# A change to a kernel

A Trainium2 kernel in Tile. Each change is traced through the code before it is run; then its result is given, and at the end why.

## The inputs

From the reference program:

~~~python
kernel_name = 'mk_xattn_seq_d2_seqx_r2_eb1a96'
~~~

The reference program's inputs, by name, type and shape:

~~~text
x: float32 [4, 1024, 1024]
ctx_2048: float32 [4, 64, 1024]
mask_Bx1xSxS2_ff0: float32 [4, 1, 1024, 64]
mask_BxS2_bf1: bool [4, 64]
L0_xattn_Wq: float32 [1024, 1024]
L0_xattn_bq: float32 [1024]
L0_xattn_Wk: float32 [1024, 256]
L0_xattn_bk: float32 [256]
L0_xattn_Wv: float32 [1024, 256]
L0_xattn_bv: float32 [256]
L0_xattn_Wo: float32 [1024, 1024]
L0_xattn_bo: float32 [1024]
L0_xattn_gamma: float32 [1024]
L0_xattn_beta: float32 [1024]
L1_xattn_Wq: float32 [1024, 1024]
L1_xattn_Wk: float32 [1024, 1024]
L1_xattn_Wv: float32 [1024, 1024]
L1_xattn_Wo: float32 [1024, 1024]
L1_xattn_ln_gamma: float32 [1024]
L1_xattn_ln_beta: float32 [1024]
L1_xattn_gate: float32 [1]
~~~

## The kernel

This version passes the check below.

~~~python
from contextlib import ExitStack
import concourse.bass as bass
import concourse.tile as tile
from concourse import mybir
from concourse.masks import make_identity
from concourse._compat import with_exitstack
F32 = mybir.dt.float32
U8 = mybir.dt.uint8
AF = mybir.ActivationFunctionType
ALU = mybir.AluOpType
AX = mybir.AxisListType
P = 128
H = 1024
KC = H // P
HK = KC // 2
HW = H // 2
B = 4
L = 1024
S = 64
NTOK = B * L
SUB = 8
TB = SUB * P
HT = TB // 2
NSUB = NTOK // P
NBLK = NTOK // TB
NPAIR = NSUB // 2
Q = 32
NQ = P // Q
QW = H // NQ
PPB = NPAIR // B
HEADS0 = 32
BY_HEAD = 16
SCALE0 = 1.0 / 32.0**0.5
SCALE1 = 64.0**-0.5
EPS0 = 1e-6
EPS1 = 1e-5
MASKED = -3.0e38
LEAST_MAX = -1.0e38
@with_exitstack
def tile_two_cross_attentions(
    ctx: ExitStack,
    tc: tile.TileContext,
    x: bass.AP,
    cx: bass.AP,
    mask0: bass.AP,
    mask1: bass.AP,
    wq0: bass.AP,
    bq0: bass.AP,
    wk0: bass.AP,
    bk0: bass.AP,
    wv0: bass.AP,
    bv0: bass.AP,
    wo0: bass.AP,
    bo0: bass.AP,
    gamma0: bass.AP,
    beta0: bass.AP,
    wq1: bass.AP,
    wk1: bass.AP,
    wv1: bass.AP,
    wo1: bass.AP,
    gamma1: bass.AP,
    beta1: bass.AP,
    gate: bass.AP,
    y: bass.AP,
):
    nc = tc.nc
    def sub_ap(t):
        return slice(t * P, (t + 1) * P)
    const = ctx.enter_context(tc.tile_pool(name="const", bufs=1))
    dram = ctx.enter_context(tc.tile_pool(name="dram", bufs=1, space=bass.MemoryType.DRAM))
    wpool = ctx.enter_context(tc.tile_pool(name="weights", bufs=7))
    small = ctx.enter_context(tc.tile_pool(name="small", bufs=4))
    ps_wx = ctx.enter_context(tc.tile_pool(name="ps_wx", bufs=4, space=bass.MemoryType.PSUM))
    ps_one = ctx.enter_context(tc.tile_pool(name="ps_one", bufs=2, space=bass.MemoryType.PSUM))
    ps_big = ctx.enter_context(tc.tile_pool(name="ps_big", bufs=1, space=bass.MemoryType.PSUM))
    def big():
        return ps_big.tile([P, 1024], F32, tag="big", name="big")
    def one():
        return ps_one.tile([P, 512], F32, tag="one", name="one")
    def wx():
        return ps_wx.tile([P, 512], F32, tag="wx", name="wx")
    x1 = [dram.tile([2 * P, H], F32, tag=f"x1_{t}", name=f"x1_{t}") for t in range(NPAIR)]
    p0 = [dram.tile([P, 2048], F32, tag=f"p0_{t}", name=f"p0_{t}") for t in range(NSUB)]
    p1 = [dram.tile([2 * P, H], F32, tag=f"p1_{t}", name=f"p1_{t}") for t in range(NPAIR)]
    oTd = [dram.tile([P, KC, 2 * P], F32, tag=f"oT_{t}", name=f"oTd_{t}") for t in range(NPAIR)]
    qTd = [dram.tile([P, KC, TB], F32, tag=f"qT_{t}", name=f"qTd_{t}") for t in range(NBLK)]
    v0d = dram.tile([B * S, 256], F32, tag="v0d", name="v0d")
    kTd = dram.tile([P, KC, B * S], F32, tag="kTd", name="kTd")
    vTd = dram.tile([P, KC, B * S], F32, tag="vTd", name="vTd")
    ad = dram.tile([B, H, H], F32, tag="ad", name="ad")
    bd = dram.tile([B, H, H], F32, tag="bd", name="bd")
    def open_pool(stack, name, bufs, side="left"):
        return stack.enter_context(tc.tile_pool(name=name, bufs=bufs, side=side, reuse_waits="tile"))
    def new_block(tag, name):
        return wpool.tile([P, HK, HW], F32, tag=tag, name=name)
    def block_of(w, i, j, tag, name, turned=False):
        t = new_block(tag, name)
        cols = slice(j * HW, (j + 1) * HW)
        if turned:
            rows = w.rearrange("(a k j) o -> a j k o", a=NQ, j=Q)
            for a in range(NQ):
                nc.sync.dma_start(
                    out=t[a * Q : (a + 1) * Q], in_=rows[a, :, i * HK : (i + 1) * HK, cols]
                )
        else:
            nc.sync.dma_start(
                out=t, in_=w[i * HW : (i + 1) * HW, cols].rearrange("(k p) o -> p k o", p=P)
            )
        return t
    def left_weight(w, tag, name):
        r = {"A11": block_of(w, 0, 0, tag, f"{name}_A11", True)}
        r["A12"] = block_of(w, 1, 0, tag, f"{name}_A12", True)
        r["S2"] = new_block(tag, f"{name}_S2")
        r["S3"] = block_of(w, 0, 1, tag, f"{name}_A21", True)
        r["S1"] = new_block(tag, f"{name}_S1")
        r["S4"] = new_block(tag, f"{name}_S4")
        r["A22"] = block_of(w, 1, 1, tag, f"{name}_A22", True)
        tt = nc.vector.tensor_tensor
        return r, [
            lambda: tt(r["S1"], r["S3"], r["A22"], ALU.add),
            lambda: tt(r["S3"], r["A11"], r["S3"], ALU.subtract),
            lambda: tt(r["S2"], r["S1"], r["A11"], ALU.subtract),
            lambda: tt(r["S4"], r["A12"], r["S2"], ALU.subtract),
        ]
    def right_sums(r):
        tt = nc.vector.tensor_tensor
        return [
            lambda: tt(r["T1"], r["T1"], r["B11"], ALU.subtract),
            lambda: tt(r["T2"], r["B22"], r["T1"], ALU.subtract),
            lambda: tt(r["T3"], r["T2"], r["B11"], ALU.subtract),
            lambda: tt(r["N4"], r["B21"], r["T2"], ALU.subtract),
        ]
    def right_weight(w, tag, name, turned=False):
        r = {"B11": block_of(w, 0, 0, tag, f"{name}_B11", turned)}
        r["T1"] = block_of(w, 0, 1, tag, f"{name}_B12", turned)
        r["B22"] = block_of(w, 1, 1, tag, f"{name}_B22", turned)
        r["B21"] = block_of(w, 1, 0, tag, f"{name}_B21", turned)
        for n in ("T3", "T2", "N4"):
            r[n] = new_block(tag, f"{name}_{n}")
        return r, right_sums(r)
    def run(steps):
        for s in steps:
            s()
    attention = ExitStack()
    kv0pool = open_pool(attention, "kv0", 1, "right")
    early_cm = ExitStack()
    xpools = [open_pool(early_cm, "xrows_0", 4, "right")]
    kv1_cm = ExitStack()
    kv1pool = open_pool(kv1_cm, "kv1", 2, "right")
    scratch_cm = ExitStack()
    scratch = open_pool(scratch_cm, "scratch", 1)
    cnat = []
    for i in range(2):
        t = scratch.tile([P, H], F32, tag="cnat", name=f"ctx_{i}", bufs=2)
        nc.sync.dma_start(out=t, in_=cx[i * P : (i + 1) * P, :])
        cnat.append(t)
    wkv0 = []
    for w, n in ((wk0, "wk0"), (wv0, "wv0")):
        t = wpool.tile([P, KC, 256], F32, tag="wb", name=n)
        nc.sync.dma_start(out=t, in_=w.rearrange("(k p) o -> p k o", p=P))
        wkv0.append(t)
    def constant(ap, shape, name, dt=F32, pool=const):
        t = pool.tile(shape, dt, tag=name, name=name)
        nc.sync.dma_start(out=t, in_=ap)
        return t
    bk_sb = constant(bk0, [P, 2], "bk")
    bv_sb = constant(bv0.partition_broadcast(P), [P, 256], "bv", F32, scratch)
    bq_sb = constant(bq0, [P, KC], "bq")
    gamma1_sb = constant(gamma1, [P, KC], "gamma1")
    beta1_sb = constant(beta1, [P, KC], "beta1")
    mask1_sb = constant(mask1.partition_broadcast(P), [P, B, S], "mask1", U8)
    gate_sb = constant(gate.partition_broadcast(P), [P, 1], "gate")
    w1k = {(i, j): block_of(wk1, i, j, "wb", f"wk1_{i}{j}") for j in range(2) for i in range(2)}
    w1v = {(i, j): block_of(wv1, i, j, "wb", f"wv1_{i}{j}") for j in range(2) for i in range(2)}
    w_q, w_q_sums = left_weight(wq0, "wa", "wq0")
    def load_quarters(t, rows, queue=nc.sync):
        v = rows.rearrange("(u i) (a w) -> a i u w", i=Q, a=NQ)
        for a in range(NQ):
            queue.dma_start(out=t[a * Q : (a + 1) * Q], in_=v[a])
    order = [(blk, i) for blk in range(NBLK) for i in range(4)]
    ahead = []
    free = [4, 2]
    def more_rows():
        while order and free[order[0][0] > 1]:
            blk, i = order.pop(0)
            free[blk > 1] -= 1
            xq = xpools[blk > 1].tile([P, 2 * NQ, QW], F32, tag="x", name=f"xq{blk}_{i}")
            at = blk * TB + i * 2 * P
            load_quarters(xq, x[at : at + 2 * P, :])
            ahead.append(xq)
    def done_with_rows(blk):
        free[blk > 1] += 1
        if len(xpools) > 1 or order[0][0] < 2:
            more_rows()
    more_rows()
    ident = const.tile([P, P], F32, tag="ident", name="ident")
    make_identity(nc, ident)
    key_bias = const.tile([P, B, S], F32, tag="kbias", name="key_bias")
    nc.vector.tensor_copy(key_bias, mask1_sb)
    nc.vector.tensor_scalar(key_bias, key_bias, 1.0, -MASKED, ALU.subtract, ALU.mult)
    def normalize_steps(t, eps, name, late=False):
        st = small.tile([P, 2, 6], F32, tag="st", name=f"st_{name}")
        mv = small.tile([P, 2], F32, tag="mv", name=f"mv_{name}")
        rstd = small.tile([P, 1], F32, tag="rstd", name=f"rstd_{name}")
        def stats(i):
            r = nc.vector.bn_stats(st[:, i, :], t[:, i * 512 : (i + 1) * 512])
            if late:
                tc.keep_in_program_order(r)
        def deviation():
            nc.vector.bn_aggr(mv, st.rearrange("p a b -> p (a b)"))
            nc.vector.tensor_scalar(rstd, mv[:, 1:2], eps, None, ALU.add)
            nc.scalar.activation(rstd, rstd, AF.Sqrt)
        def scale():
            nc.vector.reciprocal(rstd, rstd)
            nc.vector.tensor_scalar(t, t, mv[:, 0:1], rstd, ALU.subtract, ALU.mult)
        return [lambda: stats(0), lambda: stats(1), deviation, scale]
    def transpose_ctx(layer):
        ct = scratch.tile([P, KC, B * S], F32, tag="ct", name=f"ctxT{layer}", bufs=2)
        for k in range(KC):
            ps = one() if k % 2 else wx()
            for i in range(2):
                nc.tensor.transpose(ps[:, i * P : (i + 1) * P], cnat[i][:, sub_ap(k)], ident)
            if layer == 0 and k % 2:
                nc.scalar.copy(ct[:, k, :], ps[:, 0:256])
            elif layer == 0:
                nc.vector.tensor_copy(ct[:, k, :], ps[:, 0:256])
            else:
                nc.vector.tensor_scalar(
                    ct[:, k, :], ps[:, 0:256], gamma1_sb[:, k : k + 1], beta1_sb[:, k : k + 1],
                    ALU.mult, ALU.add,
                )
        return ct
    kv0 = kv0pool.tile([P, 2048], F32, tag="kv0", name="kv0")
    nc.gpsimd.memset(kv0, 0.0)
    k0bd = kv0[:, 0:1024].rearrange("p (b c n) -> p b c n", b=B, c=2)
    v0bd = kv0[:, 1024:2048].rearrange("p (b c i n) -> p b c i n", b=B, c=2, i=2)
    ct = transpose_ctx(0)
    for c in range(2):
        ps = one()
        for k in range(KC):
            nc.tensor.matmul(
                ps[:, 0:256], wkv0[0][:, k, sub_ap(c)], ct[:, k, :], start=(k == 0), stop=(k == KC - 1)
            )
        for j in range(4):
            q = slice(j * 32, (j + 1) * 32)
            nc.vector.tensor_scalar(
                k0bd[q, :, c, (j % 2) * S : (j % 2 + 1) * S], ps[q, 0:256].rearrange("p (b s) -> p b s", b=B),
                bk_sb[q, c : c + 1], SCALE0, ALU.add, ALU.mult,
            )
    for i in range(2):
        run(normalize_steps(cnat[i], EPS1, f"ctx{i}", True))
    for bb in range(2):
        ps = one()
        for k in range(KC):
            nc.tensor.matmul(
                ps[:, 0:256], ct[:, k, sub_ap(bb)], wkv0[1][:, k, :],
                start=(k == 0), stop=(k == KC - 1),
            )
        v = scratch.tile([P, 256], F32, tag="v0", name=f"v0_{bb}", bufs=2)
        nc.vector.tensor_tensor(v, ps[:, 0:256], bv_sb, ALU.add)
        nc.sync.dma_start(out=v0d[sub_ap(bb), :], in_=v)
    for e in range(2):
        for i in range(2):
            j = 2 * i + e
            for c in range(2):
                at = c * P + j * 32
                nc.sync.dma_start(
                    out=v0bd[e * S : (e + 1) * S, :, c, i, e * 32 : (e + 1) * 32],
                    in_=v0d[:, at : at + 32].rearrange("(b s) d -> s b d", b=B),
                )
    ct = transpose_ctx(1)
    kv1 = []
    for w, dst, n in ((w1k, kTd, "k1"), (w1v, vTd, "v1")):
        kvT = kv1pool.tile([P, KC, B * S], F32, tag="k1", name=n)
        for c in range(KC):
            ps = one() if c % 2 else wx()
            for k in range(KC):
                nc.tensor.matmul(
                    ps[:, 0:256], w[k // HK, c // HK][:, k % HK, sub_ap(c % HK)], ct[:, k, :],
                    start=(k == 0), stop=(k == KC - 1),
                )
            nc.scalar.copy(kvT[:, c, :], ps[:, 0:256])
        kv1.append((dst, kvT))
    tanh_gate = const.tile([P, 1], F32, tag="tanh", name="tanh_gate")
    nc.scalar.activation(tanh_gate, gate_sb, AF.Tanh)
    run(w_q_sums)
    def two():
        b = big()
        return [b[:, 0:512], b[:, 512:1024]]
    def turn(nat, dst, banks=None):
        for h in range(2):
            ps = banks[h] if banks else one()
            for k in range(HK):
                nc.tensor.transpose(ps[:, sub_ap(k)], nat[:, sub_ap(h * HK + k)], ident)
            nc.scalar.copy(dst(h), ps.rearrange("p (k l) -> p k l", k=HK))
    def turn_quarters(t, dst, ks):
        k0, k1 = ks
        nc.vector.transpose(
            dst.rearrange("p k (u i) -> p k u i", i=Q),
            t[:, :, k0 * Q : k1 * Q].rearrange("p u (k j) -> p k u j", j=Q),
        )
    def left_out(o, pool, name):
        a11, a21 = o[:, 0:HK, 0:P], o[:, 0:HK, P : 2 * P]
        a12, a22 = o[:, HK:KC, 0:P], o[:, HK:KC, P : 2 * P]
        s = {n: pool.tile([P, HK, P], F32, tag=n, name=f"{n}_{name}") for n in ("S1", "S2", "S4")}
        nc.vector.tensor_tensor(s["S1"], a21, a22, ALU.add)
        nc.vector.tensor_tensor(s["S2"], s["S1"], a11, ALU.subtract)
        nc.vector.tensor_tensor(a21, a11, a21, ALU.subtract)
        nc.vector.tensor_tensor(s["S4"], a12, s["S2"], ALU.subtract)
        return {"A11": a11, "A12": a12, "A22": a22, "S3": a21, **s}
    def project(a, w, r, fill, bias=None, tail=None):
        fresh = set()
        def product(bank, s, m, first, last):
            for k in range(HK):
                nc.tensor.matmul(
                    bank, a[s][:, k, :], w[m][:, k, :],
                    start=first and k == 0, stop=last and k == HK - 1, skip_group_check=True,
                )
        def add(u, n, bank):
            at = r[u][:, n * 512 : (n + 1) * 512]
            if bias is None or (u, n) in fresh:
                nc.vector.tensor_tensor(at, bank, at, ALU.add)
            else:
                fresh.add((u, n))
                at = at.rearrange("p (h s) -> p h s", s=S)
                nc.vector.tensor_tensor(
                    at, bank.rearrange("p (h s) -> p h s", s=S),
                    bias.unsqueeze(1).to_broadcast([P, 512 // S, S]), ALU.add,
                )
        share = -(-len(fill) // 7)
        def others():
            for _ in range(min(share, len(fill))):
                fill.pop(0)()
        X, V = wx(), wx()
        product(X, "A11", "B11", True, False)
        add(0, 0, X)
        others()
        product(X, "S2", "T2", False, False)
        add(1, 0, X)
        others()
        product(V, "S3", "T3", True, False)
        add(1, 1, V)
        others()
        product(X, "S1", "T1", False, False)
        add(1, 1, X)
        others()
        product(X, "S4", "B22", False, True)
        add(0, 1, X)
        others()
        if tail:
            tail()
        product(V, "A22", "N4", False, True)
        add(1, 0, V)
        others()
        W = wx()
        product(W, "A12", "B21", True, True)
        add(0, 0, W)
        others()
    def softmax_front(s, floor, name, late=False):
        mx = small.tile([P, 16], F32, tag="mx", name=f"mx_{name}")
        def largest():
            r = nc.vector.tensor_reduce(mx, s, AX.X, ALU.max)
            if late:
                tc.keep_in_program_order(r)
            if floor:
                nc.vector.tensor_scalar(mx, mx, LEAST_MAX, None, ALU.max)
        def powers():
            nc.vector.tensor_tensor(s, s, mx.unsqueeze(2).to_broadcast([P, 16, S]), ALU.subtract)
            nc.scalar.activation(s, s, AF.Exp)
        return [largest, powers]
    def softmax_back(s, name, by_chunk=None):
        sm = small.tile([P, 16], F32, tag="sm", name=f"sm_{name}")
        def total():
            nc.vector.tensor_reduce(sm, s, AX.X, ALU.add)
            nc.vector.reciprocal(sm, sm)
        def divide():
            if by_chunk is None:
                nc.vector.tensor_tensor(s, s, sm.unsqueeze(2).to_broadcast([P, 16, S]), ALU.mult)
                return
            for a in range(NQ):
                h = slice(a * 4, (a + 1) * 4)
                nc.vector.tensor_tensor(
                    by_chunk.rearrange("p (c e a j) -> p a c e j", e=2, a=NQ, j=Q)[:, a],
                    s[:, h].rearrange("p c (e j) -> p c e j", e=2),
                    sm[:, h].unsqueeze(2).unsqueeze(3).to_broadcast([P, 4, 2, Q]),
                    ALU.mult,
                )
        return [total, divide]
    scratch_cm.close()
    queries_cm = ExitStack()
    xpools.append(open_pool(queries_cm, "xrows_1", 2))
    etmp = open_pool(queries_cm, "etmp", 2)
    def rows0(blk):
        r = {
            n: new_block("wb", f"x{n}_{blk}") for n in ("B11", "B21", "T1", "B22", "T3", "T2", "N4")
        }
        sums = right_sums(r)
        taken = []
        def turn_into(name, xq, i, h):
            at = slice(i % 2 * 2 * P, (i % 2 + 1) * 2 * P)
            turn_quarters(xq, r[name][:, :, at], (h * HK, (h + 1) * HK))
        def first_half():
            for i in range(2):
                xq = ahead.pop(0)
                turn_into("B11", xq, i, 0)
                turn_into("B21", xq, i, 1)
                done_with_rows(blk)
        def b12():
            for i in range(2, 4):
                taken.append(ahead.pop(0))
                turn_into("T1", taken[-1], i, 0)
            sums[0]()
        def b22():
            for i in range(2, 4):
                turn_into("B22", taken.pop(0), i, 1)
                done_with_rows(blk)
            run(sums[1:])
        return r, {17: first_half, 25: b12, 26: b22}
    def query_steps(blk, rows):
        kept = [{} for _ in range(HK)]
        def product(bank, a, b, i, first, last):
            for k in range(HK):
                nc.tensor.matmul(
                    bank, w_q[a][:, k, sub_ap(i)], rows[b][:, k, :],
                    start=first and k == 0, stop=last and k == HK - 1, skip_group_check=True,
                )
        def keep(name, bank, i, h):
            t = kept[i][name] = etmp.tile(
                [P, HT], F32, tag=name if name == "z" else "t", name=f"{name}_{blk}_{i}",
                bufs=2 if name == "z" else 3,
            )
            m = h * HK + i
            nc.scalar.activation(t, bank, AF.Identity, bias=bq_sb[:, m : m + 1])
        def put(name, i, h, u):
            nc.sync.dma_start(out=qTd[blk][:, h * HK + i, u * HT : (u + 1) * HT], in_=kept[i][name])
        def add(name, bank, i, h, u):
            nc.vector.tensor_tensor(kept[i][name], bank, kept[i][name], ALU.add)
            put(name, i, h, u)
        def p1(i):
            X = kept[i]["X"] = wx()
            product(X, "A11", "B11", i, True, False)
            keep("e", X, i, 0)
        def p2(i):
            W = wx()
            product(W, "A12", "B21", i, True, True)
            add("e", W, i, 0, 0)
        def p6(i):
            product(kept[i]["X"], "S2", "T2", i, False, False)
            keep("z", kept[i]["X"], i, 1)
        def p7(i):
            V = kept[i]["V"] = wx()
            product(V, "S3", "T3", i, True, False)
        def p5(i):
            product(kept[i]["X"], "S1", "T1", i, False, False)
            keep("u", kept[i]["X"], i, 1)
            add("u", kept[i]["V"], i, 1, 1)
        def p4(i):
            product(kept[i]["V"], "A22", "N4", i, False, True)
            add("z", kept[i]["V"], i, 1, 0)
        def p3(i):
            product(kept[i]["X"], "S4", "B22", i, False, True)
            keep("f", kept[i]["X"], i, 0)
            put("f", i, 0, 1)
        order = [(p1, 0), (p2, 0)]
        for i in range(HK):
            order += [(p1, i + 1), (p2, i + 1)] if i + 1 < HK else []
            order += [(p, i) for p in (p6, p7, p5, p3, p4)]
        return [lambda p=p, i=i: p(i) for p, i in order]
    probs = {}
    def by_turning(t):
        return t < NSUB - SUB - 3
    queries = {}
    def load_queries(t):
        q = qpool.tile([P, KC, P], F32, tag="q", name=f"q0_{t}")
        nc.sync.dma_start(out=q, in_=qTd[t // SUB][:, :, sub_ap(t % SUB)])
        m = small.tile([P, 2, S], F32, tag="m0", name=f"m0_{t}", bufs=2)
        nc.sync.dma_start(out=m, in_=mask0[sub_ap(t), :].unsqueeze(1).to_broadcast([P, 2, S]))
        queries[t] = q, m
    def attend0(t):
        b = t * P // L
        q, mask = queries.pop(t)
        s = probs[t] = spool.tile([P, 2048], F32, tag="s", name=f"s0_{t}")
        if by_turning(t):
            quarters = s.rearrange("p (a k l) -> p a k l", a=NQ, k=16)
            heads = s.rearrange("p (e h k l) -> p e k h l", e=2, h=2, k=16)
        else:
            quarters = s.rearrange("p (k a l) -> p a k l", a=NQ, k=16)
            heads = s.rearrange("p (k e h l) -> p e k h l", e=2, h=2, k=16)
        mx = small.tile([P, 2, 16], F32, tag="mx0", name=f"mx_0_{t}")
        sm = small.tile([P, 2, 16], F32, tag="sm0", name=f"sm_0_{t}")
        n = BY_HEAD if by_turning(t) else 0
        def wide(v):
            return v.unsqueeze(2).unsqueeze(3).to_broadcast([P, v.shape[-1], 2, Q])
        def front(c):
            ps = big()
            for g in range(4):
                for i in range(2):
                    on, at = slice(i * 64, (i + 1) * 64), i * 512 + g * P
                    nc.tensor.matmul(
                        ps[:, at : at + P], q[on, c * 4 + g, :], k0bd[on, b, c, :],
                        start=True, stop=True,
                    )
            nc.vector.tensor_tensor(
                quarters[:, :, c * 8 : (c + 1) * 8], ps.rearrange("p (k a l) -> p a k l", a=NQ, l=Q),
                mask.rearrange("p e (h l) -> p (e h) l", h=2).unsqueeze(2).to_broadcast([P, NQ, 8, Q]),
                ALU.add,
            )
        def largest(e):
            nc.vector.tensor_reduce(mx[:, e], heads[:, e], AX.XY, ALU.max, negate=True)
            k = slice(0 if e else n, 16)
            if k.start < 16:
                nc.vector.tensor_tensor(heads[:, e, k], heads[:, e, k], wide(mx[:, e, k]), ALU.add)
        def some(lo, hi):
            for k in range(lo, hi):
                nc.scalar.activation(
                    heads[:, 0, k], heads[:, 0, k], AF.Exp, bias=mx[:, 0, k : k + 1],
                    accum_out=sm[:, 0, k : k + 1],
                )
        def others(e):
            k = slice(0 if e else n, 16)
            if k.start < 16:
                nc.scalar.activation(heads[:, e, k], heads[:, e, k], AF.Exp)
        def total(e):
            k = slice(0 if e else n, 16)
            if k.start < 16:
                nc.vector.tensor_reduce(sm[:, e, k], heads[:, e, k], AX.XY, ALU.add)
            nc.vector.reciprocal(sm[:, e], sm[:, e])
        def divide(e):
            nc.vector.tensor_tensor(heads[:, e], heads[:, e], wide(sm[:, e]), ALU.mult)
        exps = [lambda lo=lo: some(lo, min(lo + 4, n)) for lo in range(0, n, 4)]
        exps = exps[:1] + [lambda: others(1)] + exps[1:] if n else [lambda: others(0), lambda: others(1)]
        return front, largest, exps, total, divide
    def outputs0(t):
        b = t * P // L
        s = probs.pop(t)
        pTs = {}
        if by_turning(t):
            pq = pqpool.tile([P, NQ, 512], F32, tag="pq", name=f"pq0_{t}")
            v = p0[t].rearrange("(u i) (a w) -> a i u w", i=Q, a=NQ)
            for a in range(NQ):
                nc.gpsimd.dma_start(out=pq[a * Q : (a + 1) * Q], in_=v[a])
        def flip(c):
            pT = pTs[c] = ppool.tile([P, 8, P], F32, tag="pT", name=f"pT0_{t}_{c}")
            if by_turning(t):
                turn_quarters(pq, pT, (c * 8, (c + 1) * 8))
                return
            for i in range(2):
                ps = one()
                for g in range(4):
                    nc.tensor.transpose(ps[:, sub_ap(g)], s[:, sub_ap((c * 2 + i) * 4 + g)], ident)
                nc.scalar.copy(pT[:, i * 4 : (i + 1) * 4].rearrange("p g l -> p (g l)"), ps)
        def values(c):
            ps = one()
            for i in range(2):
                nc.tensor.matmul(
                    ps[i * 64 : (i + 1) * 64, :], v0bd[:, b, c, i, :],
                    pTs[c][:, i * 4 : (i + 1) * 4].rearrange("p g l -> p (g l)"),
                    start=True, stop=True,
                )
            oT = opool.tile([P, 4, P], F32, tag="oT", name=f"oT0_{t}_{c}")
            nc.scalar.copy(oT.rearrange("p g l -> p (g l)"), ps)
            nc.sync.dma_start(out=oTd[t // 2][:, c * 4 : (c + 1) * 4, sub_ap(t % 2)], in_=oT)
        return flip, values
    def mix(t, steps):
        front, largest, exps, total, divide = attend0(t)
        first = t % SUB == 0
        steps = list(steps)
        places = 6 if first else 5
        def other():
            nonlocal places
            for _ in range(-(-len(steps) // places)):
                steps.pop(0)()
            places -= 1
        def powers(n):
            for _ in range(n):
                if exps:
                    exps.pop(0)()
        if first:
            other()
        front(0)
        if t:
            flip, values = outputs0(t - 1)
        if (t + 1) % SUB:
            load_queries(t + 1)
        other()
        front(1)
        largest(0)
        powers(1)
        largest(1)
        powers(1)
        other()
        if t:
            flip(0)
            flip(1)
        powers(1)
        other()
        powers(2)
        total(1)
        divide(1)
        if t:
            values(0)
        other()
        powers(len(exps))
        total(0)
        divide(0)
        if t:
            values(1)
        other()
        if (t + 1) % SUB == 0 and t + 1 < NSUB:
            load_queries(t + 1)
        if by_turning(t):
            nc.gpsimd.dma_start(out=p0[t], in_=probs[t])
    rows, fills = rows0(0)
    run(fills.values())
    for dst, kvT in kv1:
        nc.sync.dma_start(out=dst, in_=kvT)
    kv1_cm.close()
    steps = query_steps(0, rows)
    rows, fills = rows0(1)
    for n, step in enumerate(steps):
        step()
        if n in fills:
            fills[n]()
    early_cm.close()
    qpool = open_pool(attention, "q0", 2, "right")
    spool = open_pool(attention, "scores", 2, "right")
    pqpool = open_pool(attention, "probsq", 2, "right")
    ppool = open_pool(attention, "probsT", 2, "right")
    opool = open_pool(attention, "outT", 3, "right")
    load_queries(0)
    for blk in range(NBLK - 1):
        steps = query_steps(blk + 1, rows)
        if blk + 2 < NBLK:
            rows, fills = rows0(blk + 2)
            def both(n, fills=fills, steps=steps):
                steps[n]()
                if n in fills:
                    fills[n]()
            steps = [lambda n=n: both(n) for n in range(28)]
        for i in range(SUB):
            lo, hi = i * 7 // 2, (i + 1) * 7 // 2
            mix(blk * SUB + i, steps[lo:hi] if i < SUB - 1 else steps[lo:])
    queries_cm.close()
    fold_cm = ExitStack()
    fold = open_pool(fold_cm, "fold", 1)
    early_cm = ExitStack()
    early = open_pool(early_cm, "early", 1)
    def chunk(w, k, name):
        t = wpool.tile([P, H], F32, tag="wb", name=f"{name}_{k}")
        nc.sync.dma_start(out=t, in_=w[sub_ap(k), :])
        return t
    def folded_queries(kT, wch, k):
        wT = wpool.tile([P, KC, P], F32, tag="wb", name=f"wq1T_{k}")
        st = [wpool.tile([P, B, 512], F32, tag="wb", name=f"a_{k}_{n}") for n in range(2)]
        def first():
            turn(wch, lambda h: wT[:, h * HK : (h + 1) * HK, :])
        def heads(cc):
            banks = [wx(), wx()]
            for c2 in range(2):
                c = 2 * cc + c2
                for e in range(2):
                    q = slice(e * S, (e + 1) * S)
                    nc.tensor.matmul(
                        banks[e][:, c2 * 256 : (c2 + 1) * 256], wT[q, c, :], kT[q, c, :],
                        start=True, stop=True,
                    )
            at = st[cc // 2].rearrange("p b (c e s) -> p c e b s", e=2, s=S)
            for e in range(2):
                nc.scalar.activation(
                    at[:, (cc % 2) * 2 : (cc % 2) * 2 + 2, e],
                    banks[e].rearrange("p (c b s) -> p c b s", c=2, b=B), AF.Copy, scale=SCALE1,
                )
            if cc % 2:
                n = cc // 2
                nc.sync.dma_start(
                    out=ad[:, sub_ap(k), n * 512 : (n + 1) * 512].rearrange("b p o -> p b o"), in_=st[n]
                )
        return [first] + [lambda cc=cc: heads(cc) for cc in range(4)]
    def folded_values(vT, wch, c):
        def keys(bp):
            st = wpool.tile([P, 2, H], F32, tag="wb", name=f"b_{c}_{bp}")
            for n in range(2):
                banks = two() if n else [one(), one()]
                for e in range(2):
                    q = slice(e * S, (e + 1) * S)
                    nc.tensor.matmul(
                        banks[e], vT[q, c, sub_ap(bp)], wch[q, n * 512 : (n + 1) * 512],
                        start=True, stop=True,
                    )
                for e in range(2):
                    nc.scalar.activation(
                        st[:, e, n * 512 : (n + 1) * 512], banks[e], AF.Copy, scale=tanh_gate[:, 0:1]
                    )
            for b2 in range(2):
                nc.sync.dma_start(
                    out=bd[bp * 2 + b2, sub_ap(c), :].rearrange("(e s) o -> s e o", e=2),
                    in_=st[b2 * S : (b2 + 1) * S],
                )
        return [lambda bp=bp: keys(bp) for bp in range(2)]
    def load_outputs(pair):
        o = (o2pool if pair else early).tile([P, KC, 2 * P], F32, tag="o2", name=f"o2_{pair}")
        nc.sync.dma_start(out=o, in_=oTd[pair])
        r = []
        for u in range(2):
            t = pair * 2 + u
            ru = (rpool.tile([P, H], F32, tag="r", name=f"r_{t}") if pair
                  else early.tile([P, H], F32, tag="r", name=f"r_{t}", bufs=2))
            nc.sync.dma_start(out=ru, in_=x[sub_ap(t), :])
            nc.gpsimd.tensor_tensor(ru, ru, bo_sb, ALU.add)
            r.append(ru)
        return o, r
    kT = fold.tile([P, KC, B * S], F32, tag="kvT", name="kT")
    nc.sync.dma_start(out=kT, in_=kTd)
    wch = chunk(wq1, 0, "wq1")
    w_o, w_o_sums = right_weight(wo0, "wa", "wo0")
    bo_sb = constant(bo0.partition_broadcast(P), [P, H], "bo", F32, fold)
    for i in range(SUB):
        ahead = chunk(wq1, i + 1, "wq1") if i + 1 < KC else None
        mix((NBLK - 1) * SUB + i, folded_queries(kT, wch, i))
        wch = ahead
        if i == 3:
            run(w_o_sums)
        if i == 5:
            first_outputs = load_outputs(0)
    flip, values = outputs0(NSUB - 1)
    for part in (flip, values):
        for c in range(2):
            part(c)
    attention.close()
    last_cm = ExitStack()
    inner = ExitStack()
    lpool = open_pool(inner, "left", 1, "right")
    o2pool = open_pool(inner, "o2", 2, "right")
    stage = ExitStack()
    rpool = open_pool(stage, "res", 6, "right")
    c2 = open_pool(stage, "const2", 1, "right")
    gamma0_sb, beta0_sb = (
        constant(ap.partition_broadcast(P), [P, H], n, F32, c2)
        for ap, n in ((gamma0, "gamma0"), (beta0, "beta0"))
    )
    vT = fold.tile([P, KC, B * S], F32, tag="kvT", name="vT")
    nc.sync.dma_start(out=vT, in_=vTd)
    def close_rows(pair, r):
        def last(u):
            t = pair * 2 + u
            nc.gpsimd.tensor_tensor(r[u], r[u], gamma0_sb, ALU.mult)
            nc.gpsimd.tensor_tensor(r[u], r[u], beta0_sb, ALU.add)
            nc.sync.dma_start(out=x1[pair][sub_ap(u), :], in_=r[u])
        steps = []
        for u in range(2):
            steps += normalize_steps(r[u], EPS0, f"0_{pair * 2 + u}", True) + [lambda u=u: last(u)]
        return steps
    lefts = {}
    def load_x1(pair):
        xq = xqpool.tile([P, 2 * NQ, QW], F32, tag="xq", name=f"xq1_{pair}")
        load_quarters(xq, x1[pair])
        return xq
    def turn_x1(pair, xq, pool=None, tag="xT"):
        xT = (pool or xTpool).tile([P, KC, 2 * P], F32, tag=tag, name=f"xT_{pair}")
        def half(h):
            turn_quarters(xq, xT[:, h * HK : (h + 1) * HK, :], (h * HK, (h + 1) * HK))
        def blocks():
            lefts[pair] = left_out(xT, lpool if pool else lxpool, f"x_{pair}")
        return [lambda: half(0), lambda: half(1), blocks]
    fill = []
    ahead_o, ahead_r = first_outputs
    ahead_a = left_out(ahead_o, lpool, "0_0")
    wch = chunk(wo1, 0, "wo1")
    for pair in range(NPAIR):
        r, a = ahead_r, ahead_a
        if pair + 1 < NPAIR:
            ahead_o, ahead_r = load_outputs(pair + 1)
        if pair < KC:
            ahead_w = chunk(wo1, pair + 1, "wo1") if pair + 1 < KC else None
            fill += folded_values(vT, wch, pair)
            wch = ahead_w
        if pair == KC + 1:
            w_a, w_a_sums = right_weight(ad[0], "wb", "a0", True)
        if pair in (NPAIR - 3, NPAIR - 2):
            fill += w_a_sums[0:2] if pair == NPAIR - 3 else w_a_sums[2:4]
        if pair == 2:
            early_cm.close()
            xTpool = open_pool(last_cm, "x1T", 1)
            lxpool = open_pool(last_cm, "leftx", 1)
            xqpool = open_pool(last_cm, "x1q", 1)
        if pair == NPAIR - 4:
            xq = load_x1(1)
        if pair == NPAIR - 3:
            fill += turn_x1(1, xq)
        def tail():
            nonlocal ahead_a
            if pair + 1 < NPAIR:
                ahead_a = left_out(ahead_o, lpool, f"0_{pair + 1}")
            else:
                turned[2]()
        project(a, w_o, r, fill, tail=tail)
        fill = close_rows(pair, r)
        if pair == NPAIR - 2:
            xq = load_x1(0)
            turned = turn_x1(0, xq, o2pool, "o2")
            fill = turned[:2] + fill
    w_b, w_b_sums = right_weight(bd[0], "wa", "b0", True)
    xq = load_x1(2)
    run(fill)
    stage.close()
    spool = open_pool(last_cm, "scores1", 4)
    pqpool = open_pool(last_cm, "p1q", 1)
    scores = {}
    def score(pair, fill):
        if pair:
            s = [spool.tile([P, H], F32, tag="s", name=f"s1_{pair}_{u}") for u in range(2)]
        else:
            both = o2pool.tile([P, 2, H], F32, tag="o2", name="s1_0")
            s = [both[:, u] for u in range(2)]
        project(lefts.pop(pair), w_a, s, fill, key_bias[:, pair // PPB, :])
        scores[pair] = [su.rearrange("p (h s) -> p h s", s=S) for su in s]
    def softmax1(pair):
        s = scores[pair]
        steps = []
        if pair in (0, NPAIR - 1):
            at_once[pair] = pqpool.tile([P, 2, H], F32, tag="pq", name=f"pn_{pair}")
        for u in range(2):
            steps += softmax_front(s[u], True, f"1_{pair}_{u}", pair == 0)
        for u in range(2):
            total, divide = softmax_back(
                s[u], f"1_{pair}_{u}", at_once[pair][:, u] if pair in at_once else None
            )
            def end(u=u, total=total, divide=divide):
                total()
                divide()
                if pair not in at_once:
                    nc.scalar.dma_start(
                        out=p1[pair][sub_ap(u), :], in_=s[u].rearrange("p h s -> p (h s)")
                    )
            steps.append(end)
        return steps
    def new_pT(pair):
        return ppool.tile([P, KC, 2 * P], F32, tag="pT", name=f"pT1_{pair}")
    def turn_at_once(pair):
        pT = new_pT(pair)
        del scores[pair]
        for u in range(2):
            turn(
                at_once[pair][:, u], lambda h: pT[:, h * HK : (h + 1) * HK, sub_ap(u)],
                two() if u else None,
            )
        return left_out(pT, lppool, f"p_{pair}")
    probs1 = {}
    at_once = {}
    def turn_p(pair):
        scores.pop(pair)
        pq = pqpool.tile([P, 2 * NQ, QW], F32, tag="pq", name=f"pq_{pair}")
        load_quarters(pq, p1[pair], nc.scalar)
        pT = new_pT(pair)
        def half(h):
            turn_quarters(pq, pT[:, h * HK : (h + 1) * HK, :], (h * HK, (h + 1) * HK))
        def blocks():
            probs1[pair] = left_out(pT, lppool, f"p_{pair}")
        return [lambda: half(0), lambda: half(1), blocks]
    score(0, w_b_sums)
    score(1, softmax1(0))
    inner.close()
    ppool = open_pool(last_cm, "probsT1", 1, "right")
    lppool = open_pool(last_cm, "leftp", 1, "right")
    rpool = open_pool(last_cm, "res1", 4, "right")
    probs1[0] = turn_at_once(0)
    for pair in range(NPAIR):
        r = []
        for u in range(2):
            ru = rpool.tile([P, H], F32, tag="r", name=f"r1_{pair}_{u}")
            nc.sync.dma_start(out=ru, in_=x1[pair][sub_ap(u), :])
            r.append(ru)
        fill = []
        if pair + 2 < NPAIR:
            fill += turn_x1(pair + 2, xq)
        if pair + 1 < NPAIR:
            fill += softmax1(pair + 1)
        if (pair + 2) % PPB == 0 and pair + 2 < NPAIR:
            b = (pair + 2) // PPB
            w_a, w_a_sums = right_weight(ad[b], "wb", f"a{b}", True)
            fill += w_a_sums
        project(probs1.pop(pair), w_b, r, fill)
        if (pair + 1) % PPB == 0 and pair + 1 < NPAIR:
            b = (pair + 1) // PPB
            w_b, w_b_sums = right_weight(bd[b], "wa", f"b{b}", True)
        else:
            w_b_sums = []
        for u in range(2):
            nc.sync.dma_start(out=y[(pair * 2 + u) * P : (pair * 2 + u + 1) * P, :], in_=r[u])
        if pair + 3 < NPAIR:
            xq = load_x1(pair + 3)
        if pair + 2 < NPAIR:
            score(pair + 2, w_b_sums[:3] + turn_p(pair + 1) + w_b_sums[3:])
        elif pair + 1 < NPAIR:
            probs1[pair + 1] = turn_at_once(pair + 1)
    last_cm.close()
    fold_cm.close()
def kernel(**inputs):
    import numpy as np
    import concourse.bacc as bacc
    from concourse.bass_utils import run_bass_kernel_spmd
    given = {k: np.asarray(v) for k, v in inputs.items()}
    def heads0(a, axis):
        shape = a.shape
        a = a.reshape(*shape[:axis], 2, 4, 4, 32, *shape[axis + 1 :])
        return np.swapaxes(a, axis + 1, axis + 2).reshape(shape)
    def columns(a):
        return a.reshape(-1, P).T
    ins = {
        "x": given["x"].reshape(NTOK, H),
        "ctx": given["ctx_2048"].reshape(B * S, H),
        "mask0": given["mask_Bx1xSxS2_ff0"].reshape(NTOK, S),
        "mask1": given["mask_BxS2_bf1"],
        "wq0": heads0(given["L0_xattn_Wq"], 1),
        "bq0": columns(heads0(given["L0_xattn_bq"], 0)),
        "wk0": given["L0_xattn_Wk"],
        "bk0": columns(given["L0_xattn_bk"]),
        "wv0": given["L0_xattn_Wv"],
        "bv0": given["L0_xattn_bv"],
        "wo0": heads0(given["L0_xattn_Wo"], 0),
        "bo0": given["L0_xattn_bo"],
        "gamma0": given["L0_xattn_gamma"],
        "beta0": given["L0_xattn_beta"],
        "wq1": given["L1_xattn_Wq"].T,
        "wk1": given["L1_xattn_Wk"].T,
        "wv1": given["L1_xattn_Wv"].T,
        "wo1": given["L1_xattn_Wo"].T,
        "gamma1": columns(given["L1_xattn_ln_gamma"]),
        "beta1": columns(given["L1_xattn_ln_beta"]),
        "gate": given["L1_xattn_gate"],
    }
    nc = bacc.Bacc("TRN2", target_bir_lowering=False, num_devices=1)
    arrays, args = {}, []
    for name, a in ins.items():
        a = np.ascontiguousarray(a)
        arrays[f"in_{name}_dram"] = a
        args.append(
            nc.dram_tensor(f"in_{name}_dram", a.shape, mybir.dt.from_np(a.dtype), kind="ExternalInput").ap()
        )
    args.append(nc.dram_tensor("out_dram", (NTOK, H), F32, kind="ExternalOutput").ap())
    with tile.TileContext(nc) as tc:
        tile_two_cross_attentions(tc, *args)
    r = run_bass_kernel_spmd(nc, [arrays], core_ids=[0])
    return r.results[0]["out_dram"].reshape(B, L, H)
~~~

## The check

Each version is built for the chip and then run in the instruction-level simulator with its race detector on. The run must end, and the outputs must be finite and agree with the reference within bounds. A version can fail by a data race, a semaphore race, a deadlock, NaN or inf, wrong values, a read of memory that it has not written, or a refusal by the build. The simulator fills memory that was never written with NaN and refuses most reads of bytes that still belong to an earlier tile. Tile gives a tile its slot at its first write; tiles of one tag take their slots in the order in which the code first writes them, while other ready work may be reordered; a deadlock over slots is found when the kernel is built.

## Change 1, to the kernel above

~~~diff
--- before.py
+++ after.py
@@ -71,12 +71,11 @@
     wpool = ctx.enter_context(tc.tile_pool(name="weights", bufs=7))
     small = ctx.enter_context(tc.tile_pool(name="small", bufs=4))
     ps_wx = ctx.enter_context(tc.tile_pool(name="ps_wx", bufs=4, space=bass.MemoryType.PSUM))
-    ps_one = ctx.enter_context(tc.tile_pool(name="ps_one", bufs=2, space=bass.MemoryType.PSUM))
-    ps_big = ctx.enter_context(tc.tile_pool(name="ps_big", bufs=1, space=bass.MemoryType.PSUM))
+    ps_big = ctx.enter_context(tc.tile_pool(name="ps_big", bufs=2, space=bass.MemoryType.PSUM))
     def big():
         return ps_big.tile([P, 1024], F32, tag="big", name="big")
     def one():
-        return ps_one.tile([P, 512], F32, tag="one", name="one")
+        return big()[:, 0:512]
     def wx():
         return ps_wx.tile([P, 512], F32, tag="wx", name="wx")
     x1 = [dram.tile([2 * P, H], F32, tag=f"x1_{t}", name=f"x1_{t}") for t in range(NPAIR)]
@@ -287,12 +286,11 @@
     def two():
         b = big()
         return [b[:, 0:512], b[:, 512:1024]]
-    def turn(nat, dst, banks=None):
-        for h in range(2):
-            ps = banks[h] if banks else one()
-            for k in range(HK):
-                nc.tensor.transpose(ps[:, sub_ap(k)], nat[:, sub_ap(h * HK + k)], ident)
-            nc.scalar.copy(dst(h), ps.rearrange("p (k l) -> p k l", k=HK))
+    def turn(nat, dst):
+        ps = big()
+        for k in range(KC):
+            nc.tensor.transpose(ps[:, sub_ap(k)], nat[:, sub_ap(k)], ident)
+        nc.scalar.copy(dst, ps.rearrange("p (k l) -> p k l", k=KC))
     def turn_quarters(t, dst, ks):
         k0, k1 = ks
         nc.vector.transpose(
@@ -535,6 +533,7 @@
         s = probs.pop(t)
         pTs = {}
         if by_turning(t):
+            nc.gpsimd.dma_start(out=p0[t], in_=s)
             pq = pqpool.tile([P, NQ, 512], F32, tag="pq", name=f"pq0_{t}")
             v = p0[t].rearrange("(u i) (a w) -> a i u w", i=Q, a=NQ)
             for a in range(NQ):
@@ -544,42 +543,41 @@
             if by_turning(t):
                 turn_quarters(pq, pT, (c * 8, (c + 1) * 8))
                 return
-            for i in range(2):
-                ps = one()
-                for g in range(4):
-                    nc.tensor.transpose(ps[:, sub_ap(g)], s[:, sub_ap((c * 2 + i) * 4 + g)], ident)
-                nc.scalar.copy(pT[:, i * 4 : (i + 1) * 4].rearrange("p g l -> p (g l)"), ps)
-        def values(c):
-            ps = one()
-            for i in range(2):
-                nc.tensor.matmul(
-                    ps[i * 64 : (i + 1) * 64, :], v0bd[:, b, c, i, :],
-                    pTs[c][:, i * 4 : (i + 1) * 4].rearrange("p g l -> p (g l)"),
-                    start=True, stop=True,
-                )
-            oT = opool.tile([P, 4, P], F32, tag="oT", name=f"oT0_{t}_{c}")
+            turn(s[:, c * 1024 : (c + 1) * 1024], pT)
+        def values():
+            oT = opool.tile([P, KC, P], F32, tag="oT", name=f"oT0_{t}")
+            ps = big()
+            for c in range(2):
+                for i in range(2):
+                    nc.tensor.matmul(
+                        ps[i * 64 : (i + 1) * 64, c * 512 : (c + 1) * 512], v0bd[:, b, c, i, :],
+                        pTs[c][:, i * 4 : (i + 1) * 4].rearrange("p g l -> p (g l)"),
+                        start=True, stop=True,
+                    )
             nc.scalar.copy(oT.rearrange("p g l -> p (g l)"), ps)
-            nc.sync.dma_start(out=oTd[t // 2][:, c * 4 : (c + 1) * 4, sub_ap(t % 2)], in_=oT)
+            nc.sync.dma_start(out=oTd[t // 2][:, :, sub_ap(t % 2)], in_=oT)
         return flip, values
-    def mix(t, steps):
+    turned = {}
+    def mix(t, count):
         front, largest, exps, total, divide = attend0(t)
-        first = t % SUB == 0
-        steps = list(steps)
-        places = 6 if first else 5
+        places = 5
         def other():
-            nonlocal places
-            for _ in range(-(-len(steps) // places)):
-                steps.pop(0)()
+            nonlocal count, places
+            for _ in range(-(-count // places)):
+                next(work)
+                count -= 1
             places -= 1
         def powers(n):
             for _ in range(n):
                 if exps:
                     exps.pop(0)()
-        if first:
-            other()
+        def values(u):
+            if u in turned:
+                turned.pop(u)[1]()
+        def flip(u):
+            for c in range(2):
+                turned[u][0](c)
         front(0)
-        if t:
-            flip, values = outputs0(t - 1)
         if (t + 1) % SUB:
             load_queries(t + 1)
         other()
@@ -589,27 +587,25 @@
         largest(1)
         powers(1)
         other()
-        if t:
-            flip(0)
-            flip(1)
+        if t and not by_turning(t - 1):
+            values(t - 2)
+            flip(t - 1)
         powers(1)
         other()
         powers(2)
+        values(t - 2)
         total(1)
         divide(1)
-        if t:
-            values(0)
+        if t and not by_turning(t - 1):
+            values(t - 1)
         other()
+        if t and by_turning(t - 1):
+            flip(t - 1)
         powers(len(exps))
         total(0)
         divide(0)
-        if t:
-            values(1)
+        turned[t] = outputs0(t)
         other()
-        if (t + 1) % SUB == 0 and t + 1 < NSUB:
-            load_queries(t + 1)
-        if by_turning(t):
-            nc.gpsimd.dma_start(out=p0[t], in_=probs[t])
     rows, fills = rows0(0)
     run(fills.values())
     for dst, kvT in kv1:
@@ -624,27 +620,10 @@
     early_cm.close()
     qpool = open_pool(attention, "q0", 2, "right")
     spool = open_pool(attention, "scores", 2, "right")
-    pqpool = open_pool(attention, "probsq", 2, "right")
+    pqpool = open_pool(attention, "probsq", 1, "right")
     ppool = open_pool(attention, "probsT", 2, "right")
-    opool = open_pool(attention, "outT", 3, "right")
+    opool = open_pool(attention, "outT", 2, "right")
     load_queries(0)
-    for blk in range(NBLK - 1):
-        steps = query_steps(blk + 1, rows)
-        if blk + 2 < NBLK:
-            rows, fills = rows0(blk + 2)
-            def both(n, fills=fills, steps=steps):
-                steps[n]()
-                if n in fills:
-                    fills[n]()
-            steps = [lambda n=n: both(n) for n in range(28)]
-        for i in range(SUB):
-            lo, hi = i * 7 // 2, (i + 1) * 7 // 2
-            mix(blk * SUB + i, steps[lo:hi] if i < SUB - 1 else steps[lo:])
-    queries_cm.close()
-    fold_cm = ExitStack()
-    fold = open_pool(fold_cm, "fold", 1)
-    early_cm = ExitStack()
-    early = open_pool(early_cm, "early", 1)
     def chunk(w, k, name):
         t = wpool.tile([P, H], F32, tag="wb", name=f"{name}_{k}")
         nc.sync.dma_start(out=t, in_=w[sub_ap(k), :])
@@ -653,7 +632,7 @@
         wT = wpool.tile([P, KC, P], F32, tag="wb", name=f"wq1T_{k}")
         st = [wpool.tile([P, B, 512], F32, tag="wb", name=f"a_{k}_{n}") for n in range(2)]
         def first():
-            turn(wch, lambda h: wT[:, h * HK : (h + 1) * HK, :])
+            turn(wch, wT)
         def heads(cc):
             banks = [wx(), wx()]
             for c2 in range(2):
@@ -680,7 +659,7 @@
         def keys(bp):
             st = wpool.tile([P, 2, H], F32, tag="wb", name=f"b_{c}_{bp}")
             for n in range(2):
-                banks = two() if n else [one(), one()]
+                banks = two()
                 for e in range(2):
                     q = slice(e * S, (e + 1) * S)
                     nc.tensor.matmul(
@@ -709,23 +688,59 @@
             nc.gpsimd.tensor_tensor(ru, ru, bo_sb, ALU.add)
             r.append(ru)
         return o, r
-    kT = fold.tile([P, KC, B * S], F32, tag="kvT", name="kT")
-    nc.sync.dma_start(out=kT, in_=kTd)
-    wch = chunk(wq1, 0, "wq1")
-    w_o, w_o_sums = right_weight(wo0, "wa", "wo0")
-    bo_sb = constant(bo0.partition_broadcast(P), [P, H], "bo", F32, fold)
+    def other_work(rows):
+        nonlocal fold, early, bo_sb, w_o, first_outputs
+        for blk in range(1, NBLK):
+            steps = query_steps(blk, rows)
+            fills = {}
+            if blk + 1 < NBLK:
+                rows, fills = rows0(blk + 1)
+            for n, step in enumerate(steps):
+                step()
+                if n in fills:
+                    fills[n]()
+                if n == len(steps) - 1:
+                    load_queries(blk * SUB)
+                yield
+        queries_cm.close()
+        fold = open_pool(fold_cm, "fold", 1)
+        early = open_pool(early_cm, "early", 1)
+        kT = fold.tile([P, KC, B * S], F32, tag="kvT", name="kT")
+        nc.sync.dma_start(out=kT, in_=kTd)
+        wch = chunk(wq1, 0, "wq1")
+        w_o, w_o_sums = right_weight(wo0, "wa", "wo0")
+        bo_sb = constant(bo0.partition_broadcast(P), [P, H], "bo", F32, fold)
+        for k in range(KC):
+            ahead = chunk(wq1, k + 1, "wq1") if k + 1 < KC else None
+            for step in folded_queries(kT, wch, k):
+                step()
+                yield
+            wch = ahead
+            if k == 3:
+                run(w_o_sums)
+            if k == 5:
+                first_outputs = load_outputs(0)
+    fold_cm, early_cm = ExitStack(), ExitStack()
+    fold = early = bo_sb = w_o = first_outputs = None
+    work = other_work(rows)
+    AHEAD = 4
+    def go_on(n):
+        for _ in range(n):
+            next(work)
+    n = 28 * (NBLK - 1) - AHEAD
+    go_on(AHEAD)
+    last = NSUB - SUB
+    for t in range(last):
+        mix(t, (t + 1) * n // last - t * n // last)
+    go_on(2 * AHEAD)
+    n = 5 * KC - 2 * AHEAD
     for i in range(SUB):
-        ahead = chunk(wq1, i + 1, "wq1") if i + 1 < KC else None
-        mix((NBLK - 1) * SUB + i, folded_queries(kT, wch, i))
-        wch = ahead
-        if i == 3:
-            run(w_o_sums)
-        if i == 5:
-            first_outputs = load_outputs(0)
-    flip, values = outputs0(NSUB - 1)
-    for part in (flip, values):
-        for c in range(2):
-            part(c)
+        mix(last + i, (i + 1) * n // SUB - i * n // SUB)
+    next(work, None)
+    flip, values = turned.pop(NSUB - 1)
+    for c in range(2):
+        flip(c)
+    values()
     attention.close()
     last_cm = ExitStack()
     inner = ExitStack()
@@ -840,10 +855,7 @@
         pT = new_pT(pair)
         del scores[pair]
         for u in range(2):
-            turn(
-                at_once[pair][:, u], lambda h: pT[:, h * HK : (h + 1) * HK, sub_ap(u)],
-                two() if u else None,
-            )
+            turn(at_once[pair][:, u], pT[:, :, sub_ap(u)])
         return left_out(pT, lppool, f"p_{pair}")
     probs1 = {}
     at_once = {}
~~~

### Trace

1. The diff, hunk by hunk.
 - PSUM: `ps_one` goes, `ps_big` gets `bufs=2`, and `one()` becomes `big()[:, 0:512]`.
 - `turn(nat, dst)`: eight transposes into one big tile, then one ScalarE copy.
 - `outputs0`: the store to `p0[t]` moves in. `flip` uses `turn`, and `values()` covers both chunks in one big tile and one `oT` of [P, 8, P].
 - `mix(t, count)`: pulls steps from the generator `work`. `turned` holds the flip/values pairs, and values of a turned sub-block come two trips later.
 - Pools: `probsq` 2→1, `outT` 3→2 with doubled tiles.
 - `other_work` takes over blocks 1 to 3, closing `queries_cm`, opening `fold` and `early`, and the folded queries. The driver loops are new.
 - `folded_values` and `turn_at_once` use `two()` and the new `turn`.

2. PSUM space. `wx` is 4 × 2 KiB and `big` is 2 × 4 KiB, together 16 KiB, which is exactly the eight banks. Does any matmul cross a bank? `front` writes at `i * 512 + g * P`, `values` at `c * 512`, `turn` at multiples of 128, and `two()` halves are one bank each. None crosses. Only engine reads span two banks (ScalarE in `turn` and `values`), and the Trainium skill states that one instruction may read several PSUM banks.

3. Row tiles and accumulation flags. In `values`, `ps[i * 64 : (i + 1) * 64, c * 512 : ...]` with K=128 puts i=0 in quadrants 0-1 and i=1 in 2-3. The Trainium skill says a starting matmul clears bits per bank and quadrant written, so neither group disturbs the other, and each is a single matmul anyway. In `keys`, e=0 and e=1 are different row tiles but go to the two halves of a big tile, hence different banks. `front` likewise separates i by 512 columns.

4. Layout of the merged copies. Old `flip` put chunk `(c * 2 + i) * 4 + g` of `s` at pT index `i * 4 + g`. The new one transposes `s[:, c*1024:...]` block k to index k; with k = 4i+g these are the same. Old `oT` was stored at `c * 4` + g; the new one has column c·512 + g·128 + l, index 4c+g. `turn_at_once` passes `pT[:, :, sub_ap(u)]`, shape [P, 8, 128], against `ps` viewed as [P, 8, 128]. Shapes agree.

5. Number of generator steps. Blocks 1 to 3 give 28 × 3 = 84 yields. `go_on(4)` takes 4, and n = 80 is spread over 24 trips: t=0 gets 3, t=7 gets 26−23 = 3, t=23 gets 80−76 = 4. The sum is 84. Then `go_on(8)` and 32 over eight trips at 4 each make 40 = 5 × KC. The last `next(work, None)` runs the tail with a default. Inside `mix`, `other()` is called five times with `places` 5..1, so all of `count` is spent and no division by zero occurs. No StopIteration.

6. Is every query tile loaded before its pop? `load_queries(8)` runs at step 28. After t=6, 4+23 = 27 steps are done, so step 28 is the first `other()` of mix(7). Step 56: 54 are done after t=14, so it is the second step in mix(15). Step 84 is the fourth in mix(23). Each precedes mix(8), mix(16), mix(24). t=0 is loaded by `load_queries(0)` before the first `mix`, and the other t are loaded inside mix(t−1). The call follows `step()` for the final `p4`, so all writes of `qTd[blk]` precede it in the code. Slots: during mix(7) q(7) is live and q(6) is finished, so two `q` and two `m0` slots suffice, even before front(1).

7. `turned` bookkeeping. mix(0): `values(-2)` finds nothing; `turned[0]` is set at the end. mix(1): `by_turning(0)`, so flip(0) late. mix(2): values(0), flip(1). The switch is at 21: mix(21) does values(19), then flip(20) late. mix(22): values(20), flip(21), a second values(20) that is a no-op, then values(21). mix(31): flip(30), values(30), stores 31. The tail does flip(31) and values(31). All 32 columns of `oTd` are written once, before pairs beyond 0 load them; pair 0 was written by mix(3).

8. Slots against this delay.
 - `probsT`, two slots: flip(t−1) needs both, freed by values(t−2), which comes earlier in every path, including trip 22.
 - `probsq`, one slot: pq(t) is first written at the end of mix(t), after flip(t−1) read pq(t−1).
 - `scores`, two slots: s(t) is last read by the p0 store in mix(t) or by flip(t) in mix(t+1), before s(t+2) is written.
 - `big`: each tile is written and evacuated before the code moves two big tiles on; front is drained by VectorE, the others by ScalarE. No holder waits for a later big tile. No cycle is found.

9. p0 round trip. `nc.gpsimd.dma_start(out=p0[t], in_=s)` is followed at once by loads from `p0[t]` on the same queue. The Trainium skill says same-queue DMAs are not ordered for such a read. Here `p0[t]` is a pool tile in DRAM, so the write-then-read dependency is tracked and a completion wait is placed. `s` at that point is after `divide(0)` and `divide(1)`, so it holds the final probabilities.

10. `wx` and `etmp` when steps interleave: `mix` itself allocates no `wx`; query steps hold at most X(i), X(i+1), W, V, four slots, in the unchanged order. Folded steps use two banks at a time, after all query steps ended. The `wb` order stays wch0, wch1, wT0, a_0_0, a_0_1, wch2, with wch0 freed by its `turn`.

11. Names and pool stack. `nonlocal fold, early, bo_sb, w_o, first_outputs` are bound in the outer function before `work` starts; `fold_cm` and `early_cm` too. `ahead` inside `other_work` is local, while `rows0` uses the outer list. Outer `turned` is later rebound to a list, after the last `mix`. `last` in `close_rows` is its own function. `queries_cm` is closed at the 85th `next`, before mix(24), after every query step, and is the top of the left side. `first_outputs` is set after k=5's steps, long before use.

12. SBUF: `probsq` drops 8 KiB, `outT` goes from 6 to 8 KiB, so the right side shrinks by 6 KiB; the left side is unchanged.

13. The riskiest new access is flip(t−1) into `pT` with values delayed by two trips and only two slots; `values(t - 2)` preceding `flip(t - 1)` on both paths closes it. No fault was found, so the forecast is that the version passes, with the residual risk in slot scheduling.

Verdict before the run: it passes the check (chance of passing: 86 in 100).

### Result

The version passed the check. It also gave the right result on a Trainium2 chip.

## Why change 1 passed

A near version deadlocked:

~~~text
DeadlockException: Deadlock detected!
Tile vT_4214 (needed by I-4215, InstDMACopy from kernel.py::758) is waiting for a slot of tag 'kvT' of pool 'fold' (bufs=1); all of that tag's slots are held by kT_3160.
Tile m0_25_3275 (needed by I-3276, InstDMACopy from kernel.py::475) is waiting for a slot of tag 'm0' of pool 'small' (bufs=2); all of that tag's slots are held by m0_23_2969, m0_24_3147.
Tile pT0_21_0_3000 (needed by I-3006, InstTensorCopy from kernel.py::549) is waiting for a slot of tag 'pT' of pool 'probsT' (bufs=2); all of that tag's slots are held by pT0_20_0_2947, pT0_20_1_2949.
[cut]
~~~

From that version to this one (the hunks that bear on the fault; 4 others are left out):

~~~diff
--- before.py
+++ after.py
@@ -591,4 +589,5 @@
         other()
         if t and not by_turning(t - 1):
+            values(t - 2)
             flip(t - 1)
         powers(1)
~~~

The tightest place is trip t=22. `by_turning(t)` holds for t up to 20, so sub-block 20 is flipped late in `mix(21)`, while sub-block 21 is flipped early in `mix(22)`. At that moment both `probsT` slots hold the two halves of sub-block 20, and only `values(20)` reads them. In this version `values(t - 2)` stands before `flip(t - 1)`, so both slots free first.

The near version lacks that one line. There `values(20)` comes only after `powers(2)`, behind `flip(21)`. Its message fits: `pT0_21_0_3000` waits for a `probsT` slot held by `pT0_20_0_2947` and `pT0_20_1_2949`. The cycle likely closes through PSUM, since the message is cut: the transposes of `flip(21)` take both `big` slots and wait to be copied out, and `values(20)` needs a later `big` tile. The waits of `vT_4214` and `m0_25_3275` look like consequences. The four other hunks are not printed; the line above the diff says that they do not bear on the fault. The deciding rule comes from the description of the check and the message: tiles of a tag take slots in code order, and a slot cycle is refused at build.

The trace in hindsight. The forecast was right. Steps 7 and 8 decided it: trip 22 was run and `values(20)` placed before `flip(21)`. Two false statements lie off that path. Step 2 says "Only engine reads span two banks (ScalarE in `turn` and `values`)": VectorE also spans two, adding the mask from the whole `ps` in `front`. Step 8 says of `big` "front is drained by VectorE, the others by ScalarE": through `one()`, VectorE also drains `k0bd`, the `v` sums and layer 1 of `transpose_ctx`. Recounted, the 84 and 40 steps, the query loads at steps 28, 56 and 84 and the 6 KiB saving hold. The pass settles the slot scheduling left open in step 13; the chip run was right too.

To carry over. When a change delays the consumer of a double-buffered tile, run the trip where two paths of the loop meet, and check that the old tiles' reader stands before the new tiles' writer, including when both draw on one PSUM tag.
